# A change to a kernel

A Trainium2 kernel in raw Bass. Each change is traced through the code before it is run; then its result is given, and at the end why.

## The inputs

From the reference program:

~~~python
kernel_name = 'mk_xattn_ffn_d2_seqx_r4_43a457'
~~~

The reference program's inputs, by name, type and shape:

~~~text
x: float32 [16, 256, 256]
ctx_1024: float32 [16, 256, 256]
L0_xattn_igate_w: float32 [8, 768]
L0_xattn_igate_b: float32 [8]
L0_xattn_fgate_w: float32 [8, 768]
L0_xattn_fgate_b: float32 [8]
L0_xattn_ln_scale: float32 [256]
L0_ffn_gate_w: float32 [16, 256]
L0_ffn_Wg: float32 [16, 512, 256]
L0_ffn_Wu: float32 [16, 512, 256]
L0_ffn_Wd: float32 [16, 256, 512]
L0_ffn_Ws_g: float32 [512, 256]
L0_ffn_Ws_u: float32 [512, 256]
L0_ffn_Ws_d: float32 [256, 512]
L1_ffn_Wg: float32 [256, 8]
L1_ffn_bg: float32 [8]
L1_ffn_W1: float32 [8, 256, 1024]
L1_ffn_b1: float32 [8, 1024]
L1_ffn_W2: float32 [8, 1024, 256]
L1_ffn_b2: float32 [8, 256]
L1_ffn_gamma: float32 [256]
L1_ffn_beta: float32 [256]
~~~

## The kernel

This version passes the check below. Parts that the changes do not touch are left out, as marked.

~~~python
import numpy as np
import concourse.bass as bass
from concourse import mybir
from contextlib import ExitStack
FP = mybir.dt.float32
BF = mybir.dt.bfloat16
U32 = mybir.dt.uint32
I32 = mybir.dt.int32
FR = mybir.dt.float32r
ALU = mybir.AluOpType
ACT = mybir.ActivationFunctionType
AX = mybir.AxisListType
B, S, D, NH = 16, 256, 256, 8
# ... lines 14 to 17 left out
TS = 256
TILES = (2 * N + E1 * (TS - 1)) // TS
EPS = 1e-5
REG = N + TS
R32 = float(np.sqrt(32.0))
SLROWS = (E1 * REG + TS + 1023) // 1024 * 1024
# ... lines 24 to 30 left out
    def of(self, *key):
        if not self.end:
            return self.sem, 1
        return self.sem, self.at[key]
    def all(self):
        return self.sem, self.end or 1
class Bank:
    def __init__(self, t):
        self.t, self.until = t, None
    def take(self, sig, *key):
        was, self.until = self.until, (sig, key)
        return was[0].of(*was[1]) if was else None
class Turns:
    def __init__(self, banks):
        self.banks, self.i, self.got = banks, -1, {}
    def take(self, use, sig, *key):
        self.i = (self.i + 1) % len(self.banks)
        bank = self.banks[self.i]
        self.got[use] = bank.t
        return bank.t, bank.take(sig, *key)
    def of(self, *use):
        return self.got.get(use, self.banks[0].t)
# ... lines 53 to 59 left out
def build(nc, A, out):
    ctx = ExitStack()
    with ctx:
# ... lines 63 to 74 left out
        dZ = dram("dZ", [N + TS, D])
        dSL = dram("dSL", [SLROWS, 16])
        dOUT = dram("dOUT", [N + TS, D])
        quad = ctx.enter_context(nc.psum_tensor("quad", [128, 4, 512], FP))
        banks = [Bank(quad[:, i, :]) for i in range(4)]
        banks += [Bank(ctx.enter_context(nc.psum_tensor(f"pb{i}", [128, 512], FP))) for i in range(4, 8)]
# ... lines 81 to 184 left out
        def pe_stage1(pe):
            pe.wait_ge(*const_g.of("stri"))
            def q_transposed(b):
                bank, was = misc.take(("q", b), a_prep, "qT", b)
# ... lines 189 to 196 left out
            def gates(g):
                bank, was = misc.take(("gate", g), v_prep, "rows", g)
# ... lines 199 to 213 left out
            def gate_cols(g):
                pe.wait_ge(*a_prep.of("wf", g))
                srcs = [r_a[:, 0:128], r_a[:, 128:256], r_ee[:, 0:128], r_ee[:, 128:256], r_wf[:, 0:128], r_wf[:, 128:256]]
                for i0, i1 in ((0, 4), (4, 6)):
                    bank, was = misc.take(("cols", g, i0), a_prep, "cols", g, i0)
# ... lines 219 to 254 left out
            def h_transposed(b):
                bank, was = misc.take(("H", b), v_tail, b, "Hl")
# ... lines 257 to 264 left out
            def router(b):
                bank, was = misc.take(("lg", b), a_tail, "lg", b)
# ... lines 267 to 280 left out
            def up(p, f, m):
                if p or f:
                    pe.wait_ge(*(a_ffn.of("gelu", *prev(p, f)) if m == 0 else v_ffn.of("gf", *prev(p, f))))
# ... lines 284 to 294 left out
            def down(p, tt):
                bank, was = misc.take(("dn", p, tt), v_ffn, "ys", p, tt)
# ... lines 297 to 307 left out
            def scores_transposed(r):
                bank, was = misc.take(("sc", r), a_rt, "sc", r)
# ... lines 310 to 315 left out
            def picks_transposed(r):
                bank, was = misc.take(("ix", r), v_rt, "idx", r)
# ... lines 318 to 402 left out
        def dve_stage1(v):
# ... lines 404 to 527 left out
            def gate_up(p, f):
                v.wait_ge(*a_ffn.of("gelu", p, f))
# ... lines 530 to 693 left out
        def act_stage1(a):
# ... lines 695 to 699 left out
            def forget_log(g):
# ... lines 701 to 703 left out
                a.activation(r_l[:, :], r_l[:, :], ACT.Ln, bias=ones[:, 0:1]).then_inc(*a_prep.up("ln", g))
            def forget_exp(g):
                a.wait_ge(*v_prep.of("t", g))
                a.activation(r_ee[:, :], r_t[:, :], ACT.Exp, scale=-1.0)
                a.activation(r_wf[:, 0:128], r_a[:, 0:128], ACT.Exp, bias=r_nM[:, 127:128])
                a.activation(r_wf[:, 128:256], r_nM[:, 128:256], ACT.Exp, bias=r_M[:, 127:128]).then_inc(*a_prep.up("wf", g))
            def cols_copy(g):
# ... lines 711 to 717 left out
                a.activation(cols[g % 2][:, 2:4, :], bank[:, 256:512].rearrange("p (i t) -> p i t", i=2), ACT.Identity,
                             scale=R32, bias=epsc[:, 0:1]).then_inc(*a_prep.up("cols", g, 0))
# ... lines 720 to 729 left out
            def decay(b, c):
# ... lines 731 to 738 left out
                for h in range(NH):
                    col = 32 * (b % 4) + h
                    ins = a.activation(Dm[b % 2][:, c, h, :], MB[b % 2][:, h, 128 * c:128 * c + 128], ACT.Exp,
                                       bias=cols[b // 4 % 2][:, c, col:col + 1])
# ... lines 743 to 759 left out
            def gelu(p, f):
# ... lines 761 to 763 left out
                a.activation(gs[f % 2][:, :], banks[4].t[:, :], ACT.Gelu).then_inc(*a_ffn.up("gelu", p, f))
# ... lines 765 to 778 left out
            for s in STEPS1:
# ... lines 780 to 783 left out
                if s % 2 == 0:
                    if p is not None:
                        h_round(p, 0)
                        gelu(p, 1)
# ... lines 788 to 795 left out
                    if p is not None:
                        gelu(p, 2)
# ... lines 798 to 803 left out
                    if p is not None:
                        gelu(p, 3)
# ... lines 806 to 813 left out
                    if p1 is not None:
                        gelu(p1, 0)
# ... lines 816 to 1045 left out
        def pe_stage2(pe):
            def x_transposed(x, bp):
                bank, was = tb_ex.take((x, bp), v_ex, "xl", x, bp)
# ... lines 1049 to 1054 left out
            def up(x, f, m):
                bank = banks[2 * m + f % 2]
                was = bank.take(*((a_ex, "gelu", x, f) if m == 0 else (v_ex, "gf", x, f)))
# ... lines 1058 to 1070 left out
            def down(x, tt):
                bank, was = yb_ex.take((x, tt), a_ex, "y", x, tt)
# ... lines 1073 to 1096 left out
        def dve_stage2(v):
# ... lines 1098 to 1106 left out
            def gate_up(x, f):
                v.wait_ge(*a_ex.of("gelu", x, f))
# ... lines 1109 to 1119 left out
            for x in range(E0):
# ... lines 1121 to 1130 left out
                if x == 3:
                    v.wait_ge(*sl_g.of("rows"))
                    v.tensor_scalar(sli[:, :], sli[:, :], TS - 1, None, ALU.bitwise_and).then_inc(*v_sl.up("in tile"))
                    v.wait_ge(*v_sl.of("in tile"))
                    v.tensor_scalar(slz[:, :, 1:2].bitcast(I32), sli[:, :].unsqueeze(2), N, None, ALU.add).then_inc(*v_sl.up("empty"))
        def act_stage2(a):
# ... lines 1137 to 1148 left out
            def gelu(x, f):
# ... lines 1150 to 1152 left out
                a.activation(eg[f % 2][:, :], banks[f % 2].t[:, :], ACT.Gelu).then_inc(*a_ex.up("gelu", x, f))
# ... lines 1154 to 1168 left out
            for x in range(E0 + 1):
                for f in range(4):
                    if x < E0:
                        gelu(x, f)
# ... lines 1173 to 1235 left out
        FULL, PARTS = 2 * N // TS, E1 - 1
# ... lines 1237 to 1250 left out
        before = M4.ring("before", 2, [128, 8, 5])
# ... lines 1252 to 1302 left out
        def pe_stage3(pe):
            def own_scores(b):
                bank, was = sb3.take((b,), v_l1, "S", b)
# ... lines 1306 to 1315 left out
            def attend(b):
                bank, was = qb3.take((b,), v_l1, "x3", b)
# ... lines 1318 to 1321 left out
                s, q_ = S3[b % 6], Q3[b // 2 % 2][:, chunks(b), :]
                pe.matmul(bank[:, 0:256], s[:, 0, :], q_[:, 0, :], start=True, stop=True)
                pe.matmul(bank[:, 256:512], s[:, 1, :], q_[:, 0, :], start=True, stop=False)
                pe.matmul(bank[:, 256:512], s[:, 2, :], q_[:, 1, :], start=False, stop=True).then_inc(*pe_l1.up("Q", b))
            def z_transposed(b):
                bank, was = tb3.take((b,), a_l1, "zT", b)
# ... lines 1328 to 1336 left out
            def logits(j):
                was = banks[6].take(v_l1, "l", j)
# ... lines 1339 to 1348 left out
            def places(j):
                was = banks[7].take(v_r3, j, "place")
# ... lines 1351 to 1376 left out
            was = banks[6].take(v_r3, "cnt")
            pe.wait_ge(*was)
            pe.matmul(banks[6].t[:, 0:8], ones[:, 0:128], before[(PAIRS - 1) % 2][:, :, 4], start=True, stop=True).then_inc(*pe_l1.up("n"))
        def dve_stage3(v):
# ... lines 1381 to 1462 left out
                v.tensor_tensor_scan(flat5(before[p % 2]), flat5(carry), flat5(firsts[p % 2]), 0.0, ALU.mult, ALU.add).then_inc(*v_r3.up(p, "before"))
# ... lines 1464 to 1493 left out
            v.tensor_scalar(t256[:, :], ti[:, :], float(TS), None, ALU.mult).then_inc(*v_r3.up("tables"))
# ... lines 1495 to 1542 left out
            v.scalar_tensor_tensor(out=hi[:, :, :], in0=per_row(t256), scalar=float(TS), in1=per_expert(1), op0=ALU.add, op1=ALU.min).then_inc(*v_r3.up("hi"))
# ... lines 1544 to 1569 left out
            v.tensor_scalar(key[:, :, :], val[:, :, :], float(TS // 2), 0.0, ALU.add, ALU.min).then_inc(*v_r3.up("back"))
# ... lines 1571 to 1593 left out
        def act_stage3(a):
            a.dma_start(w1r[:, :, :], A["L1g"].rearrange("(k p) e -> p k e", p=128)).then_inc(*r3_ld.up("w", by=16))
            a.dma_start(bgr[:, :], to_all(A["bg"], E1)).then_inc(*r3_ld.up("b", by=16))
            def normed(dst, kind, key, b):
                j = b // 2
                a.wait_ge(*v_l1.of(*(("zb", j) if kind == 0 else ("xb", j) if j < 4 else ("zb", j - 2))))
                for c in range(2 * (b % 2), 2 * (b % 2) + 2):
                    ins = a.activation(dst[:, c, :], x2[j % 4][:, c, :], ACT.Identity, scale=sm3[j % 2][:, kind, c, 8:9],
                                       bias=sm3[j % 2][:, kind, c, 10:11])
# ... lines 1603 to 1609 left out
            def add_q(b):
# ... lines 1611 to 1613 left out
                for c in range(2 * (b % 2), 2 * (b % 2) + 2):
                    ins = a.activation(x[:, c, :], x[:, c, :], ACT.Identity, scale=s[:, c, 11:12], bias=s[:, c, 10:11])
# ... lines 1616 to 1634 left out
            for i in STEPS:
# ... lines 1636 to 1649 left out
                if i == 2:
                    a.wait_ge(*c3_g.of("zer"))
                    for d_ in (dOUT, dZ):
                        a.dma_start(by_chunk(d_[N:N + TS, :]), zer[:, :, :]).then_inc(*pad_st.up("zer", by=16))
# ... lines 1654 to 1700 left out
            ctxT_in(0)
            ctxT_in(1)
            for s in sc_st:
                sp.wait_ge(*s.all())
            x_in(0)
            x_in(1)
            ctxT_in(2)
            x_in(2)
            ctxT_in(3)
            x_in(3)
            ctxT_in(4)
            for i in STEPS:
                if at(i) is not None:
                    sp.wait_ge(*v_l1.of("x3", 2 * i + 1))
                    sp.dma_start(by_chunk(out[pair_rows(i), :]), x2[i % 4][:, :, :]).then_inc(*x3_st[i % 4].up(i, by=16))
                    if i and at(i + 4) is not None:
                        ctxT_in(i + 4)
                    sp.wait_ge(*a_l1.of("z", 2 * i + 1))
                    for d_ in (dZ, dOUT):
                        sp.dma_start(by_chunk(d_[pair_rows(i), :]), z3[i % 3][:, :, :]).then_inc(*z_st[i % 3].up(i, by=16))
                if at(i + 4) is not None:
                    x_in(i + 4)
            for s in (*x3_st, *z_st):
                sp.wait_ge(*s.all())
        M4.st.close()
        M7 = Mem()
        w2r = M7.ring("w2r", 3, [128, 2048])
        w1p = M7.ring("w1p", 2, [128, 2, H1])
        xf = M7.ring("xf", 2, [128, 2, TS // 2])
        xs = M7.ring("xs", 3, [128, 2, D])
        es = M7.ring("es", 6, [128, 2, 2])
        b1c = M7.ring("b1c", 6, [128, 8])
        b2c = M7.ring("b2c", 4, [128, D])
        wh = M7.ring("wh", 3, [128, 1024], FR)
        hh = M7.ring("hh", 2, [128, 4, TS], FR)
        hl = M7.ring("hl", 2, [128, 4, TS], FR)
        xh = M7.ring("xh", 2, [128, 2, TS], FR)
        xl = M7.ring("xl", 2, [128, 2, TS], FR)
        gl = M7.ring("gl", 3, [128, 2, TS])
        wl = M7.ring("wl", 3, [128, 1024], FR)
        y1 = M7.ring("y1", 2, [128, 2, D])
        w1f = W1[:, :, :, :].rearrange("p x k f -> p (x k) f")
        es_ld, b1_ld = ring("tile_loaded", 6), ring("tile_b1_loaded", 6)
        gz_ld = ring("tile_x_gathered", 3)
        b2_ld = ring("tile_b2_loaded", 4)
        w2_ld = ring("tile_w2_loaded", 3)
        w1p_ld = ring("part_w1_loaded", 2)
        sy_st = sig("tile_y_added")
        pe_t, v_t, a_t = sig("pe_tile"), sig("dve_tile"), sig("act_tile")
        ab4 = in_turn(banks[1:4])
        UNITS = []
        for i in range(VISITS):
            UNITS.append((i, 1, 0))
            if i:
                UNITS.append((i - 1, 2, 1))
            UNITS += [(i, 1, 1), (i, 2, 0)]
        UNITS.append((VISITS - 1, 2, 1))
        UNIT = {u: n for n, u in enumerate(UNITS)}
        def hidden(i, half):
            return (2 * i + half) % 2
        def width(i):
            return TS if ORDER[i] < FULL else TS // 2
        def blocks(i):
            return range(width(i) // 128)
        def whole(i):
            return width(i) < TS
        def remainder(i):
            return ORDER[i] - FULL
        def pe_stage4(pe):
            def x_transposed(i):
                was = banks[0].take(a_t, "xh", i) if whole(i) else banks[0].take(v_t, "xl", i)
                if was:
                    pe.wait_ge(*was)
                pe.wait_ge(*gz_ld[i % 3].of(i))
                tv = banks[0].t[:, :].rearrange("p (k t) -> p k t", k=2)
                for k in range(2):
                    for c in blocks(i):
                        ins = pe.transpose(tv[:, k, 128 * c:128 * c + 128], xs[i % 3][:, c, 128 * k:128 * k + 128], ident[:, :])
                ins.then_inc(*pe_t.up("x", i))
            def up(i, half):
# ... lines 1781 to 1789 stand in the diff
                            pe.wait_ge(*a_t.of("xh", i))
                    elif q_ == 0:
                        pe.wait_ge(*v_t.of("w", n))
                        if half == 0:
                            pe.wait_ge(*v_t.of("xl", i))
                    for c in range(2):
# ... lines 1796 to 1802 stand in the diff
                        for ww, xx in ((vh, xh), (vh, xl), (vl, xh)):
                            for k in range(2):
                                ins = pe.matmul(bank[:, TS * c:TS * c + width(i)], ww[:, k, fs], xx[i % 2][:, k, 0:width(i)], start=m == 0, stop=m == 5)
                                m += 1
                    ins.then_inc(*pe_t.up("up", i, half, q_))
            def down(i, half):
                n = UNIT[i, 2, half]
                s = hidden(i, half)
                for tt in blocks(i):
                    bank = banks[4 + 2 * (i % 2) + tt]
                    if half == 0:
                        was = bank.take(v_t, "y", i, tt)
                        if was:
                            pe.wait_ge(*was)
                    if tt == 0:
                        pe.wait_ge(*v_t.of("w", n))
                        pe.wait_ge(*v_t.of("hl", i, half, 1))
                    m = 0
                    for c in range(4):
                        for a_, b_ in ((hh, wh), (hh, wl), (hl, wh)):
                            ins = pe.matmul(bank.t[:, 0:256], a_[s][:, c, 128 * tt:128 * tt + 128], b_[n % 3][:, 256 * c:256 * c + 256],
                                            start=half == 0 and m == 0, stop=half == 1 and m == 11)
                            m += 1
                ins.then_inc(*pe_t.up("dn", i, half))
            x_transposed(0)
            for i, kind, half in UNITS:
                if kind == 1:
                    up(i, half)
                    if half == 0 and i + 1 < VISITS:
                        x_transposed(i + 1)
                else:
                    down(i, half)
        def freed(n):
            i, kind, half = UNITS[n]
            return ("up", i, half, 1) if kind == 1 else ("dn", i, half)
        def w1_src(r, half):
            return w1f[:, bass.ds(r * 2, 2), 512 * half:512 * half + 512]
        def w2_src(i, half):
            return w2r[i % 3][:, 1024 * half:1024 * half + 1024]
        def w_dst(t, kind):
            return t[:, :].rearrange("p (k f) -> p k f", k=2) if kind == 1 else t[:, :]
        def dve_stage4(v):
            regs = {}
            def expert(i):
                if i not in regs:
                    regs[i] = v.value_load(te[0:1, 0, ORDER[i]:ORDER[i] + 1], min_val=0, max_val=E1 - 1)
                    regs.pop(i - 2, None)
                return regs[i]
            def w_low(n):
                i, kind, half = UNITS[n]
                if whole(i) and kind == 1:
                    return
                if n >= 3:
                    v.wait_ge(*pe_t.of(*freed(n - 3)))
                src = w1_src(expert(i), half) if kind == 1 else w2_src(i, half)
                if (kind, half) == (2, 1):
                    v.wait_ge(*w2_ld[i % 3].of(i))
                    v.tensor_copy(w_dst(wh[n % 3], kind), src).then_inc(*v_t.up("wh", n))
                    v.wait_ge(*v_t.of("wh", n))
                else:
                    v.wait_ge(*a_t.of("w", n))
                v.tensor_tensor(w_dst(wl[n % 3], kind), src, w_dst(wh[n % 3], kind), ALU.subtract).then_inc(*v_t.up("w", n))
            def x_low(i):
                if whole(i):
                    return
                v.wait_ge(*a_t.of("xh", i))
                v.tensor_tensor(xl[i % 2][:, :, :], banks[0].t[:, :].rearrange("p (k t) -> p k t", k=2), xh[i % 2][:, :, :],
                                ALU.subtract).then_inc(*v_t.up("xl", i))
            w_low(0)
            w_low(1)
            x_low(0)
            for n, (i, kind, half) in enumerate(UNITS):
                if n + 2 < len(UNITS):
                    w_low(n + 2)
                if kind == 1:
                    for q_ in range(2):
                        v.wait_ge(*a_t.of("hh", i, half, q_))
                        w = slice(0, width(i))
                        v.tensor_tensor(hl[hidden(i, half)][:, 2 * q_:2 * q_ + 2, w], gl[(2 * (2 * i + half) + q_) % 3][:, :, w],
                                        hh[hidden(i, half)][:, 2 * q_:2 * q_ + 2, w], ALU.subtract).then_inc(*v_t.up("hl", i, half, q_))
                    if half == 0 and i + 1 < VISITS:
                        x_low(i + 1)
                elif half == 1:
                    v.wait_ge(*pe_t.of("dn", i, 1))
                    v.wait_ge(*b2_ld[i % 4].of(i))
                    if i >= 2:
                        v.wait_ge(*sy_st.of(i - 2))
                    for tt in blocks(i):
                        v.tensor_tensor(y1[i % 2][:, tt, :], banks[4 + 2 * (i % 2) + tt].t[:, 0:256], b2c[i % 4][:, :], ALU.add).then_inc(*v_t.up("y", i, tt))
                    tt = blocks(i)[-1]
                    v.wait_ge(*v_t.of("y", i, tt))
                    v.tensor_scalar(y1[i % 2][:, tt, :], y1[i % 2][:, tt, :], es[i % 6][:, tt, 0:1], None, ALU.mult).then_inc(*v_t.up("yw", i))
        def act_stage4(a):
            regs = {}
            def expert(i):
                if i not in regs:
                    if i == FIRST:
                        a.wait_ge(*v_r3.of("part tiles"))
                    regs[i] = a.value_load(te[0:1, 0, ORDER[i]:ORDER[i] + 1], min_val=0, max_val=E1 - 1)
                    regs.pop(i - 2, None)
                return regs[i]
            def w_high(n):
                i, kind, half = UNITS[n]
                if (kind, half) != (2, 1) and not (whole(i) and kind == 1):
                    if n >= 3:
                        a.wait_ge(*pe_t.of(*freed(n - 3)))
                    if kind == 2:
                        a.wait_ge(*w2_ld[i % 3].of(i))
                    src = w1_src(expert(i), half) if kind == 1 else w2_src(i, half)
                    a.copy(w_dst(wh[n % 3], kind), src).then_inc(*a_t.up("w", n))
            def x_high(i):
                a.wait_ge(*pe_t.of("x", i))
                if whole(i):
                    if remainder(i) >= 2:
                        a.wait_ge(*pe_t.of("up", ORDER.index(ORDER[i] - 2), 1, 1))
                    a.copy(xf[remainder(i) % 2][:, :, :], banks[0].t[:, :].rearrange("p (k t) -> p k t", k=2)[:, :, 0:width(i)]).then_inc(*a_t.up("xh", i))
                    return
                if i >= 2:
                    a.wait_ge(*pe_t.of("up", i - 2, 1, 1))
                a.copy(xh[i % 2][:, :, :], banks[0].t[:, :].rearrange("p (k t) -> p k t", k=2)).then_inc(*a_t.up("xh", i))
            for s in (w1_ld, pad_st, *x3_st, *z_st):
                a.wait_ge(*s.all())
            a.wait_ge(*v_r3.of("full tiles"))
            w_high(0)
            w_high(1)
            x_high(0)
            for n, (i, kind, half) in enumerate(UNITS):
                if n + 2 < len(UNITS):
                    w_high(n + 2)
                if kind == 1:
                    for q_ in range(2):
                        m = 2 * (2 * i + half) + q_
                        g_ = gl[m % 3]
                        a.wait_ge(*pe_t.of("up", i, half, q_))
                        if q_ == 0 and half == 0:
                            a.wait_ge(*b1_ld[i % 6].of(i))
                        if m >= 3:
                            j = m - 3
# ... lines 1941 to 1947 stand in the diff
                            a.wait_ge(*pe_t.of("dn", i - 1, half))
                        a.copy(hh[hidden(i, half)][:, 2 * q_:2 * q_ + 2, 0:width(i)], g_[:, :, 0:width(i)]).then_inc(*a_t.up("hh", i, half, q_))
                    if half == 0 and i + 1 < VISITS:
                        x_high(i + 1)
                elif half == 1 and width(i) == TS:
                    a.wait_ge(*v_t.of("y", i, 0))
                    a.activation(y1[i % 2][:, 0, :], y1[i % 2][:, 0, :], ACT.Copy, scale=es[i % 6][:, 0, 0:1]).then_inc(*a_t.up("yw", i))
        def pool_stage4(g):
            def gather(i):
                if i >= 3:
                    g.wait_ge(*pe_t.of("x", i - 3))
                g.wait_ge(*es_ld[i % 6].of(i))
                for c in blocks(i):
                    g.indirect_dma_start(out=xs[i % 3][:, c, :], out_offset=None, in_=dZ[:, :],
                                         in_offset=bass.IndirectOffsetOnAxis(ap=es[i % 6][:, c, 1:2].bitcast(U32), axis=0)
                                         ).then_inc(*gz_ld[i % 3].up(i, by=16))
            g.wait_ge(*pad_st.all())
            for i in range(3):
                gather(i)
            for i in range(VISITS):
                if i + 3 < VISITS:
                    gather(i + 3)
                if i == 4:
                    g.wait_ge(*ln_ld.all())
                if 0 <= i - 4 < B:
                    g.dma_start(by_chunk(out[rows(i - 4), :]), bet[:, :].unsqueeze(1).to_broadcast([128, 2, D]), accum_op=ALU.add
                                ).then_inc(*beta_st.up(i - 4, by=16))
                for tt in reversed(blocks(i)):
                    g.wait_ge(*(v_t if tt == blocks(i)[-1] else a_t).of("yw", i))
                    if i and tt == blocks(i)[-1]:
                        g.wait_ge(*sy_st.of(i - 1))
                    g.indirect_dma_start(out=dOUT[:, :], out_offset=bass.IndirectOffsetOnAxis(ap=es[i % 6][:, tt, 1:2].bitcast(U32), axis=0),
                                         in_=y1[i % 2][:, tt, :], in_offset=None, compute_op=ALU.add).then_inc(*sy_st.up(i, by=16))
            g.wait_ge(*sy_st.all())
            g.wait_ge(*beta_st.all())
        def sp_stage4(sp):
            def entries(i):
                if i >= 6:
                    sp.wait_ge(*sy_st.of(i - 6))
                if i == FIRST:
                    sp.wait_ge(*v_r3.of("part tiles"))
                r = sp.value_load(te[0:1, 1, ORDER[i]:ORDER[i] + 1], min_val=0, max_val=E1 * REG)
                sp.dma_start(es[i % 6][:, 0:len(blocks(i)), :], dSL[bass.ds(r, width(i)), 0:2].rearrange("(c p) d -> p c d", p=128)).then_inc(*es_ld[i % 6].up(i, by=16))
            def biases(i):
                r = sp.value_load(te[0:1, 0, ORDER[i]:ORDER[i] + 1], min_val=0, max_val=E1 - 1)
                if i >= 6:
                    sp.wait_ge(*a_t.of("gelu", i - 6, 1, 1))
                sp.dma_start(b1c[i % 6][:, :], A["b1"][bass.ds(r, 1), :, :].rearrange("a p c -> (a p) c")).then_inc(*b1_ld[i % 6].up(i, by=16))
                if i >= 4:
                    sp.wait_ge(*v_t.of("y", i - 4, blocks(i - 4)[-1]))
                sp.dma_start(b2c[i % 4][:, :], A["b2"][bass.ds(r, 1), :].to_broadcast([128, D])).then_inc(*b2_ld[i % 4].up(i, by=16))
            def second_w(i):
                r = sp.value_load(te[0:1, 0, ORDER[i]:ORDER[i] + 1], min_val=0, max_val=E1 - 1)
                if i >= 3:
                    sp.wait_ge(*v_t.of("w", UNIT[i - 3, 2, 1]))
                sp.dma_start(w2r[i % 3][:, :], A["W2"][bass.ds(r, 1), :, :].rearrange("a p c -> (a p) c")).then_inc(*w2_ld[i % 3].up(i, by=16))
            def first_w(i):
                j = remainder(i)
                r = sp.value_load(te[0:1, 0, ORDER[i]:ORDER[i] + 1], min_val=0, max_val=E1 - 1)
                if j >= 2:
                    sp.wait_ge(*pe_t.of("up", ORDER.index(ORDER[i] - 2), 1, 1))
                sp.dma_start(w1p[j % 2][:, :, :], A["W1"][bass.ds(r, 1), :, :].rearrange("a (k p) f -> p (a k) f", p=128)
                             ).then_inc(*w1p_ld[j % 2].up(j, by=16))
            sp.wait_ge(*sx_st.all())
            sp.wait_ge(*v_r3.of("full tiles"))
            for i in range(VISITS + 3):
                if i >= 3:
                    second_w(i - 3)
                    if whole(i - 3):
                        first_w(i - 3)
                if i < VISITS:
                    entries(i)
                if 2 <= i < VISITS + 2:
                    biases(i - 2)
                if i == 5:
                    sp.dma_start(gam[:, :], to_all(A["gamma"], D)).then_inc(*ln_ld.up("g", by=16))
                    sp.dma_start(bet[:, :], to_all(A["beta"], D)).then_inc(*ln_ld.up("b", by=16))
        M7.st.close()
        M8 = Mem()
        fsm = M8.ring("fsm", PAIRS, [128, 4, 16])
# ... lines 2028 to 2083 left out
        def act_stage5(a):
# ... lines 2085 to 2090 left out
            def squares(j):
                a.wait_ge(*v_f.of("m", j))
                for c in range(4):
                    ins = a.activation(banks[c].t[:, 0:256], zc[j][:, c, :], ACT.Square, bias=fsm[j][:, c, 11:12], accum_out=fsm[j][:, c, 13:14])
                ins.then_inc(*a_f.up("squares", j))
            for j in range(PAIRS):
                s = fsm[j]
                a.wait_ge(*v_f.of("b", j))
                for c in range(4):
# ... lines 2100 to 2102 left out
                    ins = a.activation(nc_[j % 4][:, c, :], zc[j][:, c, :], ACT.Identity, scale=s[:, c, 8:9], bias=s[:, c, 10:11])
# ... lines 2104 to 2197 left out
~~~

## The check

Each version is built for the chip and then run in the instruction-level simulator with its race detector on. The run must end, and the outputs must be finite and agree with the reference within bounds. A version can fail by a data race, a semaphore race, a deadlock, NaN or inf, wrong values, a read of memory that it has not written, or a refusal by the build. The simulator fills memory that was never written with NaN and refuses most reads of bytes that still belong to an earlier tile. The race detector takes semaphore waits and drains, with what follows from them, as order. Queue order serves between TensorE's matmuls and transposes, except in the row-tile case below; on another engine it does not order a compute instruction's write after an earlier compute instruction's read, whatever the distance. It also counts as data races, when nothing orders them, two engines on one PSUM bank and 32-partition quadrant, reads included; two matmuls from different row tiles of one tiling mode into one bank and quadrant; and two Pool instructions in which different Q7 cores both read or both write the same 16 partitions, the cores being counted from each operand's start partition. A wait on an engine's compute instruction covers its earlier compute instructions. Most reads of SBUF or PSUM bytes last written under another tensor's name are refused, padding included.

## Change 1, to the kernel above

~~~diff
--- before.py
+++ after.py
@@ -1781,9 +1781,10 @@
                 n = UNIT[i, 1, half]
                 vh, vl = (t[n % 3][:, :].rearrange("p (k f) -> p k f", k=2) for t in (wh, wl))
                 for q_ in range(2):
-                    bank, was = ab4.take((i, half, q_), a_t, "gelu", i, half, q_)
-                    if was:
-                        pe.wait_ge(*was)
+                    if q_ == 0 or not whole(i):
+                        bank, was = ab4.take((i, half, q_), a_t, "gelu", i, half, 1 if whole(i) else q_)
+                        if was:
+                            pe.wait_ge(*was)
                     if q_ == 0 and whole(i):
                         if half == 0:
                             pe.wait_ge(*w1p_ld[remainder(i) % 2].of(remainder(i)))
@@ -1796,7 +1797,7 @@
                         fs = slice(128 * (2 * q_ + c), 128 * (2 * q_ + c) + 128)
                         if whole(i):
                             for k in range(2):
-                                ins = pe.matmul(bank[:, TS * c:TS * c + width(i)], w1p[remainder(i) % 2][:, k, 512 * half:512 * half + 512][:, fs],
+                                ins = pe.matmul(bank[:, fs], w1p[remainder(i) % 2][:, k, 512 * half:512 * half + 512][:, fs],
                                                 xf[remainder(i) % 2][:, k, :], start=k == 0, stop=k == 1)
                             continue
                         m = 0
@@ -1941,7 +1942,9 @@
                             a.wait_ge(*v_t.of("hl", j // 4, j // 2 % 2, j % 2))
                         for c in range(2):
                             cc = 4 * half + 2 * q_ + c
-                            ins = a.activation(g_[:, c, 0:width(i)], ab4.of(i, half, q_)[:, TS * c:TS * c + width(i)], ACT.Gelu, bias=b1c[i % 6][:, cc:cc + 1])
+                            c0 = 2 * q_ + c
+                            pre = ab4.of(i, half, 0)[:, 128 * c0:128 * c0 + 128] if whole(i) else ab4.of(i, half, q_)[:, TS * c:TS * c + TS]
+                            ins = a.activation(g_[:, c, 0:width(i)], pre, ACT.Gelu, bias=b1c[i % 6][:, cc:cc + 1])
                         ins.then_inc(*a_t.up("gelu", i, half, q_))
                         a.wait_ge(*a_t.of("gelu", i, half, q_))
                         if q_ == 0 and i:
~~~

### Trace

1. The hunks, in order.
- Hunk 1, `up` in `pe_stage4`: `ab4.take` and its wait become conditional. For a tile with `whole(i)` true one bank of `banks[1:4]` is taken per half, at `q_ == 0`, and its release key is `("gelu", i, half, 1)`. Full tiles still take one bank per `q_` with key `q_`. It touches the rotation of `ab4`, `got`, and the waits on `a_t`.
- Hunk 2, the `whole(i)` matmul: the output moves from `bank[:, TS * c:TS * c + width(i)]` to `bank[:, fs]`. The operands `w1p`, `xf` and the flags are unchanged.
- Hunk 3, the Gelu in `act_stage4`: the input for a whole tile becomes `ab4.of(i, half, 0)[:, 128 * c0:128 * c0 + 128]` with `c0 = 2 * q_ + c`. For a full tile it becomes `[:, TS * c:TS * c + TS]`.

2. Which tiles take the new path? `whole(i)` is `width(i) < TS`, and `width(i)` is `TS // 2` = 128 when `ORDER[i] >= FULL`. These are the remainder tiles, `PARTS = E1 - 1` of them. `ORDER`, `VISITS` and `E1` are defined in lines left out. The printed lines `if remainder(i) >= 2` and the ring `w1p` of 2 are written for several such visits, so the path is taken as executed.

3. Shapes and bounds, whole tile. `fs = slice(128 * (2 * q_ + c), 128 * (2 * q_ + c) + 128)` gives:
- q_=0: columns 0:128 (c=0) and 128:256 (c=1).
- q_=1: columns 256:384 (c=0) and 384:512 (c=1).

The bank is `[128, 512]` fp32, so the last column, 511, is inside it. The moving operand `xf[...][:, k, :]` has 128 columns and matches the output width. TensorE writes fp32 to PSUM and ScalarE reads PSUM, both legal. No SBUF or PSUM space is added.

4. Do reader and writer agree on addresses? ScalarE reads `128 * c0` onward with c0 = 0, 1 at q_=0 and 2, 3 at q_=1, which are the four `fs` slices. `got[(i, half, 0)]` is stored by the take at q_=0, and the key `(i, half, 1)` is no longer asked for on whole tiles. In the PE code `bank` keeps its q_=0 value on the second trip. Each slice is written by the matmuls of the same q_ before `a.wait_ge(*pe_t.of("up", i, half, q_))` lets the read go, so no unwritten bytes are read. For full tiles `TS` equals `width(i)`, and the slice is the old one.

5. Do four groups in one bank disturb each other's sums? Each group is `start=k == 0, stop=k == 1`, two matmuls back to back. The Trainium skill, "PSUM — Partial Sum Buffer", states that a first matmul clears the written-bits of its whole bank, not the data, and warns against two groups open at once. Matmuls complete in program order. Group c0=0 has ended before c0=1 starts, and so on to c0=3. A closed group loses its bits only and is never added to again, so the values hold.

6. Release of the bank to its next user. `Bank.take` stores `(a_t, ("gelu", i, half, 1))` and hands it to the next taker as `was`. That increment sits on the last Gelu of q_=1, and a wait on an engine's compute instruction covers its earlier compute instructions, so all four reads are covered. With consecutive whole tiles and the first take landing on bank 1, the sequence is:
- (i,0) takes bank 1, (i,1) bank 2, (i+1,0) bank 3.
- (i+1,1) takes bank 1 and waits for `gelu (i,0,1)`.

Reuse across takes is ordered by `pe.wait_ge(*was)`.

7. Can the later release key deadlock? `gelu (i,0,1)` needs `up (i,0,1)` from TensorE, which stands three takes earlier in the PE program than the waiter. It also needs the `hl` of `m - 3` from VectorE, and the `hh` copy at q_=0 in front of it needs `dn (i - 1, 0)`, an earlier unit in `UNITS`. At a change from a whole to a full tile, the full tile takes two banks in one unit; the third take after (i,half) still comes at least one unit after `up(i, half)`. The Gelu waited for depends only on PE work already issued, so there is no cycle. The increments on `pe_t` and `a_t` are unchanged in number and position, which leaves each key's count as it was.

8. What goes with the skipped take at q_=1? Two things: the wait `was`, and the move to another bank. Before the change q_=0 wrote one bank and q_=1 the next, so ScalarE could read the first while TensorE filled the second. The question is whether anything now keeps the two engines apart on the shared bank.

9. TensorE, first whole tile, half 0, with the bank called X:
- Four matmuls write X[0:256], and the last carries `ins.then_inc(*pe_t.up("up", i, half, q_))` with q_=0.
- On the q_=1 trip, `if q_ == 0 or not whole(i)` is false, so there is no take and no wait.
- `if q_ == 0 and whole(i)` is false, and `elif q_ == 0` is false.
- The printed lines of `up` run from the take to the increment without a gap, and hold no other wait. Four matmuls write X[256:512] at once.

10. ScalarE, same unit. `a.wait_ge(*pe_t.of("up", i, half, q_))` with q_=0 passes after the fourth matmul, and two Gelus read X[0:128] and X[128:256] on 128 partitions. Their other waits are on `b1_ld` and on the `hl` of `m - 3`. That `hl` follows an earlier `hh`, and so only PE work from before this unit. Neither places the reads after `up (i, half, 1)`. In the other direction, TensorE waits for no `gelu (i, half, 0)` before writing X[256:512]. The ScalarE reads and the TensorE writes are therefore unordered both ways.

11. Do disjoint columns save it? The same PSUM page of the Trainium skill says that a different address in the same bank and quadrant still collides, and that guarding goes by bank and quadrant. The matmul output spans 128 partitions (the stationary slice has 128 columns), as do the reads, so all four quadrants are shared. The check counts two engines on one bank and quadrant as a data race. The missing order lies in the semaphore graph and does not depend on timing. It repeats for half 1 and for every whole tile up to the last.

12. Remaining places. `down`, `hh`, `hl` and `gl` keep their indices and waits. The reloads of `xf` and `w1p` still wait on `("up", ..., 1, 1)`, which is still raised. Full tiles keep separate banks for q_=0 and q_=1, since consecutive takes rotate.

13. Weighing. Bounds, addresses, accumulation, bank reuse and liveness close in steps 3 to 7, and the build has no new operand form to refuse. The one fault is that of steps 9 to 11: the Gelu reads of columns 0:256 and the q_=1 matmul writes of columns 256:512 of one bank, with no wait between them. The forecast is a PSUM bank conflict, reported as a data race at the first remainder tile.

Verdict before the run: it fails with a data race (chance of passing: 4 in 100).

### Result

The version failed with a data race.

~~~text
PsumBankConflict: PSUM bank conflict (core 0): Activation READ(quad) and the earlier PE WRITE(quad) both use PSUM bank 3, partitions 0-31, and nothing orders them: the earlier instruction is PE instruction #4467 and engine Activation is only synchronized with PE instructions through #4463.
Prior Instruction I-5551 :  PE Matmult out=[dt.float32@quad_set+1920:[[2048, 128], [1, 128]]] in=[dt.float32@xf0_set+128:[[256, 128], [1, 128]], dt.float32@w1p0_set+1408:[[2048, 128], [1, 128]]] start_tensor_calc=False stop_tensor_calc=True tile_size=(128, 128) tile_position=(0, 0)  update:S[pe_tile]++1
Current Instruction I-15588 : ACT Activation wait:S[dve_tile]>=93 out=[dt.float32@gl2_set:[[512, 128], [1, 128]]] in=[dt.float32@quad_set+1536:[[2048, 128], [1, 128]], dt.float32@b1c2_set:[[8, 128], [1, 1]], 1, 0] func=ActivationFunctionType.Gelu 
~~~

## Trying a fix

Steps 8 to 11 found this. Activation is synchronized through PE #4463, the last q_=0 matmul. PE #4467 writes quad_set+1920, columns 384:512 of bank 3, as the last q_=1 matmul; the Gelu reads quad_set+1536, columns 0:128. ScalarE must wait for q_=1 before its first read.

~~~diff
--- before.py
+++ after.py
@@ -1935,5 +1935,5 @@
                         m = 2 * (2 * i + half) + q_
                         g_ = gl[m % 3]
-                        a.wait_ge(*pe_t.of("up", i, half, q_))
+                        a.wait_ge(*pe_t.of("up", i, half, 1 if whole(i) else q_))
                         if q_ == 0 and half == 0:
                             a.wait_ge(*b1_ld[i % 6].of(i))
~~~

On a whole tile every Gelu now follows all eight matmuls of its half, and the next writer of the bank still waits for the Gelu of q_=1. Between its q_=0 and q_=1 groups TensorE waits for nothing, so the later wait adds no cycle. No increment, count or space changes. The remaining risk is a second fault hidden behind the first, in the changed bank rotation or in left-out lines; it looks small. Chance of passing: 93 in 100.

The patched version passed the check.

The run confirms that the later wait closes the reported conflict and that no second fault stops the patched version; it was not run on a chip. It cures the fault, and gives up the overlap of the q_=0 Gelus with the q_=1 matmuls. "ScalarE must wait for q_=1 before its first read" is too strong: a TensorE wait for `("gelu", i, half, 0)` before q_=1 would also order the two. No other printed place needs mending.

## Why change 1 failed

The rule that decides the case is that two engines on one PSUM bank and quadrant need an order whatever columns they touch; it is in the message and in the Trainium skill, "PSUM — Partial Sum Buffer". That page says an overlap on trn2 raises `PSUM_COLLISION` and gives readers wrong data, so a chip would be harmed when the accesses coincide (not run). Before the change, `ab4.take` gave each `q_` its own bank.

The trace in hindsight. Steps 9 to 11 decided it, and they hold.

Step 2 rested on left-out `ORDER`, `VISITS` and `E1`; the message, with `xf0` and `w1p0` as operands, confirms that the path runs. The patched version keeps all three hunks of the change, and its pass in the simulator supports steps 3 to 7.

To carry over. When two pieces of matmul output that had separate PSUM banks are packed into one bank, check that each read is ordered against every matmul into that bank and quadrant, not just those for its own columns: either the reader waits for the later matmuls, or they wait for the read.
